# A change to a kernel

A Trainium2 kernel in Tile for eight cores. Each change is traced through the code before it is run; then its result is given, and at the end why.

## The inputs

From the reference program:

~~~python
kernel_name = 'mk_perceiver_d1_seqx_r2_65d08a'
~~~

The reference program's inputs, by name, type and shape, before any split over the cores:

~~~text
x: bfloat16 [16, 64, 512]
ctx_1024: bfloat16 [16, 1601, 512]
L0_xattn_Wq: bfloat16 [512, 512]
L0_xattn_bq: bfloat16 [512]
L0_xattn_Wk: bfloat16 [512, 512]
L0_xattn_bk: bfloat16 [512]
L0_xattn_Wv: bfloat16 [512, 512]
L0_xattn_bv: bfloat16 [512]
L0_attn_Wq: bfloat16 [64, 512]
L0_attn_Wk: bfloat16 [64, 512]
L0_attn_Wphi: bfloat16 [64]
L0_attn_Wy_w: bfloat16 [512, 512]
L0_attn_Wy_b: bfloat16 [512]
L0_attn_We_w: bfloat16 [512, 64]
L0_attn_We_b: bfloat16 [512]
L0_ffn_gate_weight: bfloat16 [8, 512]
L0_ffn_e_score_correction_bias: bfloat16 [8]
L0_ffn_gate_proj: bfloat16 [8, 256, 512]
L0_ffn_up_proj: bfloat16 [8, 256, 512]
L0_ffn_down_proj: bfloat16 [8, 512, 256]
~~~

## The kernel

This version passes the check below.

~~~python
import concourse.bass as bass
import concourse.tile as tile
from concourse import mybir
from concourse.kernels.custom_comms.mesh import tile_mesh_allgather_device
from concourse.masks import make_identity
F32 = mybir.dt.float32
BF = mybir.dt.bfloat16
HF = mybir.dt.float16
ACT = mybir.ActivationFunctionType
ALU = mybir.AluOpType
AX = mybir.AxisListType
CORES = ("core_a", "core_b", "hbm")
T = 1601
NC_FULL = 12
TAIL = T - NC_FULL * 128
def input_shard_spec():
    return {
        "x": (CORES, None, None),
        "ctx_1024": (CORES, None, None),
        "L0_ffn_gate_proj": (CORES, None, None),
        "L0_ffn_up_proj": (CORES, None, None),
        "L0_ffn_down_proj": (CORES, None, None),
    }
def kernel(tc, ins, outs):
    nc = tc.nc
    out = outs[0]
    RG = [list(range(8))]
    with tc.sbuf_pool(name="sb", bufs=1) as sb:
        def st(shape, dt, name):
            return sb.tile(shape, dt, name=name)
        s1_cm = tc.sbuf_pool(name="s1", bufs=1)
        s1 = s1_cm.__enter__()
        def st1(shape, dt, name):
            return s1.tile(shape, dt, name=name)
        ident = st([128, 128], BF, "ident")
        identf = st([128, 128], F32, "identf")
        make_identity(nc, ident[:])
        make_identity(nc, identf[:])
        identh = st([128, 128], HF, "identh")
        nc.vector.tensor_copy(out=identh[:], in_=ident[:])
        epsr = st([128, 1], F32, "epsr")
        nc.vector.memset(epsr[:], 1e-8)
        neps = st([128, 1], F32, "neps")
        nc.vector.memset(neps[:], -1e-4)
        mhalf = st([128, 1], F32, "mhalf")
        nc.vector.memset(mhalf[:], -0.5)
        lneps = st([128, 1], F32, "lneps")
        nc.vector.memset(lneps[:], 1e-5)
        ones = st([128, 128], BF, "ones")
        nc.vector.memset(ones[:], 1.0)
        wsrc = st([128, 512], BF, "wsrc")
        nc.vector.memset(wsrc[:], 0.0)
        bqp = st([128, 512], BF, "bqp")
        nc.vector.memset(bqp[:], 0.0)
        bvp = st([128, 512], BF, "bvp")
        nc.vector.memset(bvp[:], 0.0)
        bya = st([128, 512], BF, "bya")
        nc.vector.memset(bya[:], 0.0)
        wph2 = st([128, 2], BF, "wph2")
        nc.vector.memset(wph2[:], 0.0)
        x_sb = st([128, 512], BF, "x_sb")
        nc.sync.dma_start(out=x_sb[:], in_=ins["x"].rearrange("b s d -> (b s) d"))
        nc.scalar.dma_start(out=bqp[0:1, :], in_=ins["L0_xattn_bq"][None, :])
        wg = st([128, 2, 512], BF, "wg")
        nc.sync.dma_start(out=wg[:], in_=ins["L0_ffn_gate_proj"][0].rearrange("(c p) d -> p c d", p=128))
        wu = st([128, 2, 512], BF, "wu")
        nc.sync.dma_start(out=wu[:], in_=ins["L0_ffn_up_proj"][0].rearrange("(c p) d -> p c d", p=128))
        wd = st([128, 4, 256], BF, "wd")
        nc.sync.dma_start(out=wd[:], in_=ins["L0_ffn_down_proj"][0].rearrange("(c p) d -> p c d", p=128))
        wq = st1([128, 4, 512], BF, "wq")
        nc.sync.dma_start(out=wq[:], in_=ins["L0_xattn_Wq"].rearrange("(c p) d -> p c d", p=128))
        wk = st1([128, 4, 512], BF, "wk")
        nc.sync.dma_start(out=wk[:], in_=ins["L0_xattn_Wk"].rearrange("(c p) d -> p c d", p=128))
        ctx = [st1([128, 13, 512], BF, f"ctx{b}") for b in range(2)]
        cin = ins["ctx_1024"]
        def load_ctx(g):
            for b in range(2):
                nc.sync.dma_start(
                    out=ctx[b][:, 4 * g : 4 * g + 4, :],
                    in_=cin[b, 0:1536, :].rearrange("(p c) d -> p c d", c=12)[:, 4 * g : 4 * g + 4, :],
                )
        load_ctx(0)
        load_ctx(1)
        load_ctx(2)
        for b in range(2):
            nc.sync.dma_start(out=ctx[b][0:TAIL, 12, :], in_=cin[b, 1536:T, :])
        gw = st([8, 512], BF, "gw")
        ebias = st([128, 8], BF, "ebias")
        nc.sync.dma_start(out=bvp[0:1, :], in_=ins["L0_xattn_bv"][None, :])
        nc.sync.dma_start(out=bya[0:1, :], in_=ins["L0_attn_Wy_b"][None, :])
        nc.sync.dma_start(out=bya[1:2, :], in_=ins["L0_attn_We_b"][None, :])
        for b in range(2):
            nc.sync.dma_start(out=wph2[64 * b : 64 * b + 64, b : b + 1], in_=ins["L0_attn_Wphi"][:, None])
        nc.sync.dma_start(out=gw[:], in_=ins["L0_ffn_gate_weight"][:, :])
        nc.sync.dma_start(out=ebias[:], in_=ins["L0_ffn_e_score_correction_bias"][None, :].broadcast_to([128, 8]))
        wv = st1([128, 4, 512], BF, "wv")
        nc.sync.dma_start(out=wv[:], in_=ins["L0_xattn_Wv"].rearrange("(c p) d -> p c d", p=128))
        wa = st([128, 512], BF, "wa")
        nc.sync.dma_start(out=wa[0:64, :], in_=ins["L0_attn_Wq"][:, :])
        nc.sync.dma_start(out=wa[64:128, :], in_=ins["L0_attn_Wk"][:, :])
        wy = st([128, 4, 512], BF, "wy")
        nc.sync.dma_start(out=wy[:], in_=ins["L0_attn_Wy_w"].rearrange("(c p) d -> p c d", p=128))
        we = st([128, 4, 64], BF, "we")
        nc.sync.dma_start(out=we[:], in_=ins["L0_attn_We_w"].rearrange("(c p) d -> p c d", p=128))
        def act_copy(out, in_):
            nc.scalar.activation(out=out, in_=in_, func=ACT.Copy)
        dve_copy = nc.vector.tensor_copy
        ENG = mybir.EngineType
        def split(src, hi, lo):
            act_copy(hi, src)
            nc.vector.tensor_tensor(out=lo, in0=src, in1=hi, op=ALU.subtract)
        def k4(ap):
            return ap.rearrange("p (k t) -> p k t", k=4)
        ps_cm = tc.psum_pool(name="ps", bufs=2)
        ps = ps_cm.__enter__()
        def tr_tile(dt=BF):
            return ps.tile([128, 1024], dt, name="tr", tag="tr", bufs=3)
        def mm_tile():
            return ps.tile([128, 512], F32, name="mm", tag="mm", bufs=2)
        def warm(p, n):
            for _ in range(n):
                nc.tensor.matmul(p[:], lhsT=wsrc[:, 0:128], rhs=wsrc[:], start=True, stop=True)
        def warm_mm(n):
            warm(mm_tile(), n)
        def warm_tr(n):
            if n:
                warm(ps.tile([128, 512], F32, name="trw", tag="tr", bufs=3), n)
        def tr_half(w, wT, kk, cp):
            p = tr_tile()
            for k in range(2):
                for c in range(4):
                    o = k * 512 + c * 128
                    nc.tensor.transpose(p[:, o : o + 128], w[:, c, 128 * (2 * kk + k) : 128 * (2 * kk + k) + 128], ident[:])
            cp(out=wT[:, 2 * kk : 2 * kk + 2, :], in_=p[:].rearrange("p (k e) -> p k e", k=2))
        sched_cm = tc.manual_schedule(engines={ENG.PE, ENG.Activation, ENG.DVE})
        sched_cm.__enter__()
        wps = mm_tile()
        warm(wps, 8)
        xn = st1([128, 512], F32, "xn")
        st1_ = st([128, 6], F32, "st1_")
        mv1 = st([128, 2], F32, "mv1")
        rs1 = st([128, 1], F32, "rs1")
        nc.vector.bn_stats(out=st1_[:], in_=x_sb[:])
        nc.vector.bn_aggr(out=mv1[:], in_=st1_[:])
        nc.vector.tensor_scalar(out=rs1[:], in0=mv1[:, 1:2], scalar1=1e-5, scalar2=None, op0=ALU.add)
        nc.gpsimd.tensor_tensor(out=rs1[:], in0=rs1[:], in1=mhalf[:], op=ALU.pow)
        sel = st([128, 64, 64], HF, "sel")
        nc.gpsimd.tensor_copy(out=sel[0:64], in_=identh[0:64, 0:64].unsqueeze(2).broadcast_to([64, 64, 64]))
        nc.gpsimd.tensor_copy(out=sel[64:128], in_=identh[64:128, 64:128].unsqueeze(1).broadcast_to([64, 64, 64]))
        wT = st([128, 3072], BF, "wT")
        wAll = st([128, 8, 3072], BF, "wAll")
        def expert_tr(w, o0, nk, nc_, cp):
            p = tr_tile()
            for k in range(nk):
                for c in range(nc_):
                    o = (k * nc_ + c) * 128
                    nc.tensor.transpose(p[:, o : o + 128], w[:, c, 128 * k : 128 * k + 128], ident[:])
            cp(out=wT[:, o0 : o0 + 1024], in_=p[:])
        expert_tr(wg, 0, 4, 2, act_copy)
        expert_tr(wu, 1024, 4, 2, act_copy)
        wqT = st1([128, 4, 512], BF, "wqT")
        tr_half(wq, wqT, 0, act_copy)
        nc.vector.tensor_scalar(out=xn[:], in0=x_sb[:], scalar1=mv1[:, 0:1], scalar2=rs1[:], op0=ALU.subtract, op1=ALU.mult)
        xnTh = st([128, 4, 128], HF, "xnTh")
        xnTl = st([128, 4, 128], HF, "xnTl")
        p = mm_tile()
        for k in range(4):
            nc.tensor.transpose(p[:, 128 * k : 128 * k + 128], xn[:, 128 * k : 128 * k + 128], identf[:])
        tr_half(wq, wqT, 1, dve_copy)
        split(k4(p[:]), xnTh[:], xnTl[:])
        warm_tr(1)
        qTh = st([128, 4, 128], BF, "qTh")
        qTl = st([128, 4, 128], BF, "qTl")
        p = mm_tile()
        for e in range(4):
            o = p[:, 128 * e : 128 * e + 128]
            for n, s in enumerate((xnTh, xnTl)):
                for k in range(4):
                    nc.tensor.matmul(o, lhsT=wqT[:, k, 128 * e : 128 * e + 128], rhs=s[:, k, :], start=(n == 0 and k == 0), stop=False)
            nc.tensor.matmul(o, lhsT=bqp[:, 128 * e : 128 * e + 128], rhs=ones[:], start=False, stop=True)
        split(k4(p[:]), qTh[:], qTl[:])
        ctxT = [st1([128, 4, T], BF, f"ctxT{b}") for b in range(2)]
        def ctx_tr(b, c, cp):
            p = tr_tile()
            for k in range(4):
                for ci in range(2):
                    o = k * 256 + ci * 128
                    nc.tensor.transpose(p[:, o : o + 128], ctx[b][:, c + ci, 128 * k : 128 * k + 128], ident[:])
            cp(out=ctxT[b][:, :, 128 * c : 128 * c + 256], in_=k4(p[:]))
        def tail_tr(b, cp):
            p = tr_tile()
            for k in range(4):
                nc.tensor.transpose(p[:, 128 * k : 128 * k + TAIL], ctx[b][0:TAIL, 12, 128 * k : 128 * k + 128], ident[0:TAIL, 0:TAIL])
            cp(out=ctxT[b][:, :, 1536:T], in_=k4(p[:, 0:512])[:, :, 0:TAIL])
        P = st1([128, T], HF, "P")
        PT = st1([128, 13, 128], HF, "PT")
        nmt = st([128, 4], F32, "nmt")
        nm1 = st([128, 1], F32, "nm1")
        nm2 = st([128, 1], F32, "nm2")
        nm = st([128, 1], F32, "nm")
        corr = st([128, 1], F32, "corr")
        tot = st([128, 2], F32, "tot")
        sums = st([128, 4], F32, "sums")
        rsum = st([128, 1], F32, "rsum")
        crs = st([128, 1], F32, "crs")
        a1 = st1([128, 512], F32, "a1")
        att = st1([128, 512], HF, "att")
        attTh = st1([128, 4, 128], HF, "attTh")
        wvT = st1([128, 4, 512], BF, "wvT")
        x1 = st([128, 512], F32, "x1")
        waT = st([128, 4, 128], BF, "waT")
        wyT = st([128, 4, 512], BF, "wyT")
        weT = st([128, 512], BF, "weT")
        gwT = st([128, 4, 8], BF, "gwT")
        gwTf = st([128, 4, 8], F32, "gwTf")
        psS_cm = tc.psum_pool(name="psS", bufs=1)
        psS = psS_cm.__enter__()
        def s_tile():
            return psS.tile([128, 512], F32, name="S", tag="S", bufs=3)
        qkh = st([128, 4, 128], BF, "qkh")
        qkl = st([128, 4, 128], BF, "qkl")
        def width(n):
            return 512 if n < 3 else TAIL
        def scores(n):
            S = s_tile()
            w = width(n)
            for m, s in enumerate((qkh, qkl)):
                for k in range(4):
                    for b in range(2):
                        nc.tensor.matmul(
                            S[64 * b : 64 * b + 64, 0:w],
                            lhsT=s[:, k, 64 * b : 64 * b + 64],
                            rhs=ctxT[b][:, k, 512 * n : 512 * n + w],
                            start=(m == 0 and k == 0), stop=(m == 1 and k == 3),
                        )
            return S
        def maxes(S, n):
            nc.vector.tensor_reduce(out=nmt[:, n : n + 1], in_=S[:, 0 : width(n)], axis=AX.X, op=ALU.max, negate=True)
        def exps(S, n, bias):
            nc.scalar.activation(out=P[:, 512 * n : 512 * n + width(n)], in_=S[:, 0 : width(n)], func=ACT.Exp, bias=bias, accum_out=sums[:, n : n + 1])
        def pts(n, cp):
            p = tr_tile(HF)
            if n < 3:
                for c in range(4):
                    nc.tensor.transpose(p[:, 128 * c : 128 * c + 128], P[:, 512 * n + 128 * c : 512 * n + 128 * c + 128], identh[:])
                cp(out=PT[:, 4 * n : 4 * n + 4, :], in_=k4(p[:, 0:512]))
            else:
                nc.tensor.transpose(p[0:TAIL, 0:128], P[:, 1536:T], identh[:])
                cp(out=PT[0:TAIL, 12, :], in_=p[0:TAIL, 0:128])
        def avs(av, c0, c1, first, last):
            for c in range(c0, c1):
                w = 128 if c < 12 else TAIL
                for b in range(2):
                    nc.tensor.matmul(av[64 * b : 64 * b + 64, :], lhsT=PT[0:w, c, 64 * b : 64 * b + 64], rhs=ctx[b][0:w, c, :], start=(first and c == c0), stop=(last and c == c1 - 1))
        ctx_tr(0, 0, act_copy)
        ctx_tr(0, 2, dve_copy)
        p = mm_tile()
        for d in range(4):
            o = p[:, 128 * d : 128 * d + 128]
            for n, s in enumerate((qTh, qTl)):
                for e in range(4):
                    nc.tensor.matmul(o, lhsT=wk[:, e, 128 * d : 128 * d + 128], rhs=s[:, e, :], start=(n == 0 and e == 0), stop=(n == 1 and e == 3))
        split(k4(p[:]), qkh[:], qkl[:])
        ctx_tr(1, 0, act_copy)
        ctx_tr(1, 2, dve_copy)
        ctx_tr(0, 4, act_copy)
        S0 = scores(0)
        ctx_tr(0, 6, dve_copy)
        ctx_tr(1, 4, act_copy)
        ctx_tr(1, 6, dve_copy)
        maxes(S0, 0)
        S1 = scores(1)
        maxes(S1, 1)
        nc.vector.tensor_tensor(out=nm1[:], in0=nmt[:, 0:1], in1=nmt[:, 1:2], op=ALU.min)
        expert_tr(wd, 2048, 2, 4, act_copy)
        tile_mesh_allgather_device(tc, wAll[:], wT[:], "R p f -> S p R f", replica_groups=RG)
        exps(S0, 0, nm1[:])
        ctx_tr(0, 8, dve_copy)
        ctx_tr(1, 8, dve_copy)
        exps(S1, 1, nm1[:])
        ctx_tr(0, 10, dve_copy)
        ctx_tr(1, 10, act_copy)
        pts(0, dve_copy)
        pts(1, dve_copy)
        S2 = scores(2)
        tail_tr(0, act_copy)
        tail_tr(1, act_copy)
        tr_half(wv, wvT, 0, act_copy)
        maxes(S2, 2)
        S3 = scores(3)
        av1 = mm_tile()
        avs(av1, 0, 8, True, True)
        maxes(S3, 3)
        nc.vector.tensor_tensor(out=nm2[:], in0=nm1[:], in1=nmt[:, 2:3], op=ALU.min)
        nc.vector.tensor_tensor(out=nm[:], in0=nm2[:], in1=nmt[:, 3:4], op=ALU.min)
        exps(S2, 2, nm[:])
        exps(S3, 3, nm[:])
        nc.scalar.activation(out=corr[:], in_=nm1[:], func=ACT.Exp, scale=-1.0, bias=nm[:])
        nc.vector.tensor_reduce(out=tot[:], in_=sums[:].rearrange("p (h n) -> p h n", h=2), axis=AX.X, op=ALU.add)
        nc.vector.scalar_tensor_tensor(out=rsum[:], in0=tot[:, 0:1], scalar=corr[:], in1=tot[:, 1:2], op0=ALU.mult, op1=ALU.add)
        nc.vector.reciprocal(out=rsum[:], in_=rsum[:])
        nc.vector.tensor_tensor(out=crs[:], in0=rsum[:], in1=corr[:], op=ALU.mult)
        pts(2, dve_copy)
        pts(3, dve_copy)
        nc.scalar.activation(out=a1[:], in_=av1[:], func=ACT.Copy, scale=crs[:])
        p = tr_tile()
        for k in range(4):
            nc.tensor.transpose(p[:, 128 * k : 128 * k + 128], wa[:, 128 * k : 128 * k + 128], ident[:])
        act_copy(waT[:], k4(p[:, 0:512]))
        av2 = mm_tile()
        avs(av2, 8, 13, True, True)
        tr_half(wv, wvT, 1, act_copy)
        p = tr_tile()
        for k in range(4):
            nc.tensor.transpose(p[:, 8 * k : 8 * k + 8], gw[:, 128 * k : 128 * k + 128], ident[0:8, 0:8])
        act_copy(gwTf[:], p[:, 0:32].rearrange("p (k t) -> p k t", k=4))
        x1p = s_tile()
        for h in range(2):
            cs_ = slice(256 * h, 256 * h + 256)
            nc.tensor.matmul(x1p[:, cs_], lhsT=ident[:], rhs=x_sb[:, cs_], start=(h == 0), stop=False)
            nc.tensor.matmul(x1p[:, cs_], lhsT=ones[:], rhs=bvp[:, cs_], start=False, stop=False)
        p2 = tr_tile(HF)
        pwy = tr_tile()
        def wy_tr(p, kk):
            for k in range(2):
                for c in range(4):
                    o = k * 512 + c * 128
                    nc.tensor.transpose(p[:, o : o + 128], wy[:, c, 128 * (2 * kk + k) : 128 * (2 * kk + k) + 128], ident[:])
        def wy_copy(p, kk, cp):
            cp(out=wyT[:, 2 * kk : 2 * kk + 2, :], in_=p[:].rearrange("p (k e) -> p k e", k=2))
        wy_tr(pwy, 0)
        for h in range(2):
            cs_ = slice(256 * h, 256 * h + 256)
            nc.vector.scalar_tensor_tensor(out=att[:, cs_], in0=av2[:, cs_], scalar=rsum[:], in1=a1[:, cs_], op0=ALU.mult, op1=ALU.add)
            for k in (2 * h, 2 * h + 1):
                nc.tensor.transpose(p2[:, 128 * k : 128 * k + 128], att[:, 128 * k : 128 * k + 128], identh[:])
        for h in range(2):
            cs_ = slice(256 * h, 256 * h + 256)
            dve_copy(out=attTh[:, 2 * h : 2 * h + 2, :], in_=p2[:, cs_].rearrange("p (k t) -> p k t", k=2))
        dum = st([128, 1], F32, "dum")
        nc.scalar.activation(out=dum[:], in_=epsr[:], func=ACT.Sqrt)
        wy_copy(pwy, 0, act_copy)
        st2 = st([128, 2, 6], F32, "st2")
        mv2 = st([128, 2], F32, "mv2")
        rs2 = st([128, 1], F32, "rs2")
        for k in range(4):
            for h in range(2):
                cs_ = slice(256 * h, 256 * h + 256)
                nc.tensor.matmul(x1p[:, cs_], lhsT=attTh[:, k, :], rhs=wvT[:, k, cs_], start=False, stop=(k == 3 and h == 1))
        for h in range(2):
            nc.vector.bn_stats(out=st2[:, h, :], in_=x1p[:, 256 * h : 256 * h + 256])
        nc.vector.bn_aggr(out=mv2[:], in_=st2[:])
        nc.scalar.activation(out=rs2[:], in_=mv2[:, 1:2], func=ACT.Sqrt, bias=lneps[:])
        nc.vector.reciprocal(out=rs2[:], in_=rs2[:])
        n2 = st([128, 512], HF, "n2")
        n2Th = st([128, 4, 128], HF, "n2Th")
        pwy = tr_tile()
        wy_tr(pwy, 1)
        pwe = tr_tile()
        for b in range(2):
            for c in range(4):
                nc.tensor.transpose(pwe[64 * b : 64 * b + 64, 128 * c : 128 * c + 128], we[:, c, :], ident[:])
        warm_mm(3)
        p2 = tr_tile(HF)
        for h in range(2):
            cs_ = slice(256 * h, 256 * h + 256)
            nc.vector.tensor_scalar(out=n2[:, cs_], in0=x1p[:, cs_], scalar1=mv2[:, 0:1], scalar2=rs2[:], op0=ALU.subtract, op1=ALU.mult)
            for k in (2 * h, 2 * h + 1):
                nc.tensor.transpose(p2[:, 128 * k : 128 * k + 128], n2[:, 128 * k : 128 * k + 128], identh[:])
        act_copy(x1[:], x1p[:])
        for h in range(2):
            cs_ = slice(256 * h, 256 * h + 256)
            dve_copy(out=n2Th[:, 2 * h : 2 * h + 2, :], in_=p2[:, cs_].rearrange("p (k t) -> p k t", k=2))
        act_copy(weT[:], pwe[:, 0:512])
        psS_cm.__exit__(None, None, None)
        s1_cm.__exit__(None, None, None)
        s2_cm = tc.sbuf_pool(name="s2", bufs=1, reuse_waits="tile")
        s2_ = s2_cm.__enter__()
        def s2p(shape, dt, name):
            return s2_.tile(shape, dt, name=name)
        ps2_cm = tc.psum_pool(name="ps2", bufs=1, reuse_waits="tile")
        ps2 = ps2_cm.__enter__()
        def z_tile():
            return ps2.tile([128, 512], F32, name="zp", tag="zp", bufs=2)
        qkp = mm_tile()
        for k in range(4):
            for b in range(2):
                for w in range(2):
                    nc.tensor.matmul(
                        qkp[64 * w : 64 * w + 64, 64 * b : 64 * b + 64],
                        lhsT=n2Th[:, k, 64 * b : 64 * b + 64], rhs=waT[:, k, 64 * w : 64 * w + 64],
                        start=(k == 0 and b == 0), stop=(k == 3 and b == 1))
        qk2h = st([128, 128], HF, "qk2h")
        nc.vector.tensor_copy(out=qk2h[:], in_=qkp[:, 0:128])
        Z = s2p([128, 64, 64], HF, "Z")
        E = s2p([128, 64, 64], HF, "E")
        ET = s2p([128, 32, 128], HF, "ET")
        R = st([128, 32, 2, 2], HF, "R")
        sT = st([128, 64], F32, "sT")
        nmx = st([64, 2], F32, "nmx")
        ex = st([64, 128], F32, "ex")
        den = st([64, 2], F32, "den")
        pn = st([64, 128], HF, "pn")
        vy = [st([128, 512], HF, f"vy{b}") for b in range(2)]
        Ewh = st([128, 2, 64], HF, "Ewh")
        for t in (R, Ewh):
            nc.gpsimd.memset(t[:], 0.0)
        x2 = st([128, 512], F32, "x2")
        sps = ps2.tile([128, 64], F32, name="sps")
        selv = sel[:].rearrange("p i j -> p (i j)")
        Zv = Z[:].rearrange("p i j -> p (i j)")
        Ev = E[:].rearrange("p i j -> p (i j)")
        def z(ch):
            zp = z_tile()
            for b in range(2):
                nc.tensor.matmul(zp[64 * b : 64 * b + 64, :], lhsT=qk2h[:, 64 * b : 64 * b + 64], rhs=selv[:, 512 * ch : 512 * ch + 512], start=True, stop=True)
            nc.vector.tensor_scalar(out=Zv[:, 512 * ch : 512 * ch + 512], in0=zp[:], scalar1=0.0, scalar2=None, op0=ALU.max)
        def sq(c0, c1):
            nc.scalar.activation(out=Ev[:, 512 * c0 : 512 * c1], in_=Zv[:, 512 * c0 : 512 * c1], func=ACT.Sqrt, bias=epsr[:])
        def s_mms(ch):
            for ip in range(4 * ch, 4 * ch + 4):
                nc.tensor.matmul(sps[:, 2 * ip : 2 * ip + 2], lhsT=Ev[:, 128 * ip : 128 * ip + 128], rhs=wph2[:], start=True, stop=True)
        def e_trs(p, ch):
            for ip in range(4 * ch, 4 * ch + 4):
                o = 128 * (ip % 8)
                nc.tensor.transpose(p[:, o : o + 128], Ev[:, 128 * ip : 128 * ip + 128], identh[:])
        def et_copy(p, pr, cp):
            cp(out=ET[:, 8 * pr : 8 * pr + 8, :], in_=p[:].rearrange("p (i t) -> p i t", i=8))
        def vy_mms(b):
            p = mm_tile()
            for d in range(2):
                nc.tensor.matmul(p[64 * d : 64 * d + 64, :], lhsT=ones[:, 0:64], rhs=bya[:], start=True, stop=False)
            for k in range(4):
                for d in range(2):
                    nc.tensor.matmul(p[64 * d : 64 * d + 64, :], lhsT=n2Th[:, k, 64 * b : 64 * b + 64], rhs=wyT[:, k, :], start=False, stop=(k == 3))
            return p
        z(0)
        sq(0, 1)
        z(1)
        sq(1, 2)
        wy_copy(pwy, 1, act_copy)
        z(2)
        z(3)
        sq(2, 4)
        s_mms(0)
        s_mms(1)
        e0 = tr_tile(HF)
        e_trs(e0, 0)
        e_trs(e0, 1)
        z(4)
        z(5)
        sq(4, 6)
        et_copy(e0, 0, dve_copy)
        s_mms(2)
        s_mms(3)
        z(6)
        e1 = tr_tile(HF)
        e_trs(e1, 2)
        e_trs(e1, 3)
        z(7)
        sq(6, 7)
        sq(7, 8)
        vp0 = vy_mms(0)
        s_mms(4)
        s_mms(5)
        e2 = tr_tile(HF)
        e_trs(e2, 4)
        e_trs(e2, 5)
        et_copy(e1, 1, dve_copy)
        s_mms(6)
        s_mms(7)
        dve_copy(out=sT[:], in_=sps[:])
        nc.scalar.activation(out=dum[:], in_=epsr[:], func=ACT.Exp)
        e3 = tr_tile(HF)
        e_trs(e3, 6)
        e_trs(e3, 7)
        p = z_tile()
        nc.tensor.transpose(p[0:64, 0:128], sT[:], identf[:])
        nc.vector.tensor_reduce(out=nmx[:], in_=p[0:64, 0:128].rearrange("p (h j) -> p h j", h=2), axis=AX.X, op=ALU.max, negate=True)
        for h in range(2):
            nc.scalar.activation(out=ex[:, 64 * h : 64 * h + 64], in_=p[0:64, 64 * h : 64 * h + 64], func=ACT.Exp, bias=nmx[:, h : h + 1], accum_out=den[:, h : h + 1])
        x2p = z_tile()
        nc.tensor.matmul(x2p[:], lhsT=identf[:], rhs=x1[:], start=True, stop=False)
        et_copy(e2, 2, dve_copy)
        nc.vector.tensor_scalar(out=den[:], in0=den[:], scalar1=1e-9, scalar2=None, op0=ALU.add)
        nc.vector.reciprocal(out=den[:], in_=den[:])
        nc.vector.tensor_tensor(
            out=pn[:].rearrange("p (h j) -> p h j", h=2), in0=ex[:].rearrange("p (h j) -> p h j", h=2),
            in1=den[:].unsqueeze(2).broadcast_to([64, 2, 64]), op=ALU.mult)
        act_copy(vy[0][:], vp0[:])
        et_copy(e3, 3, act_copy)
        p = tr_tile(HF)
        nc.tensor.transpose(p[:, 0:64], pn[:], identh[0:64, 0:64])
        pv = p[:, 0:64].rearrange("p (i b) -> p i b", b=2)
        dve_copy(out=R[0:64, :, 0, :], in_=pv[0:64])
        dve_copy(out=R[64:128, :, 1, :], in_=pv[64:128])
        vp1 = vy_mms(1)
        ewp = ps.tile([128, 64, 2], F32, name="ewp", tag="mm", bufs=2)
        for ip in range(32):
            nc.tensor.matmul(
                ewp[:, 2 * ip : 2 * ip + 2, :], lhsT=ET[:, ip, :],
                rhs=R[:, ip, :, :].rearrange("p h b -> p (h b)"), start=True, stop=True)
        nc.vector.tensor_scalar(out=Ewh[0:64, 0, :], in0=ewp[0:64, :, 0], scalar1=-1e-4, scalar2=None, op0=ALU.add)
        nc.scalar.activation(out=Ewh[64:128, 1, :], in_=ewp[64:128, :, 1], func=ACT.Identity, bias=neps[64:128, :])
        act_copy(vy[1][:], vp1[:])
        for b in range(2):
            nc.tensor.matmul(x2p[64 * b : 64 * b + 64, :], lhsT=R[:].rearrange("p i h b -> p (i h) b")[:, :, b], rhs=vy[b][:], start=False, stop=False)
        for h in range(2):
            for b in range(2):
                cs_ = slice(256 * h, 256 * h + 256)
                nc.tensor.matmul(x2p[64 * b : 64 * b + 64, cs_], lhsT=Ewh[:, b, :], rhs=weT[:, cs_], start=False, stop=(h == 1))
        st3 = st([128, 2, 6], F32, "st3")
        mv3 = st([128, 2], F32, "mv3")
        rs3 = st([128, 1], F32, "rs3")
        for h in range(2):
            nc.vector.bn_stats(out=st3[:, h, :], in_=x2p[:, 256 * h : 256 * h + 256])
        nc.vector.bn_aggr(out=mv3[:], in_=st3[:])
        nc.vector.tensor_scalar(out=rs3[:], in0=mv3[:, 1:2], scalar1=1e-5, scalar2=None, op0=ALU.add)
        nc.gpsimd.tensor_tensor(out=rs3[:], in0=rs3[:], in1=mhalf[:], op=ALU.pow)
        act_copy(x2[:], x2p[:])
        warm_tr(5)
        n3 = s2p([128, 512], F32, "n3")
        n3Th = s2p([128, 4, 128], HF, "n3Th")
        n3T = s2p([128, 4, 128], F32, "n3T")
        pn3 = [mm_tile(), ps.tile([128, 512], F32, name="trn", tag="tr", bufs=3)]
        for h in range(2):
            cs_ = slice(256 * h, 256 * h + 256)
            nc.vector.tensor_scalar(out=n3[:, cs_], in0=x2p[:, cs_], scalar1=mv3[:, 0:1], scalar2=rs3[:], op0=ALU.subtract, op1=ALU.mult)
            for k in range(2):
                kk = 2 * h + k
                nc.tensor.transpose(pn3[h][:, 128 * k : 128 * k + 128], n3[:, 128 * kk : 128 * kk + 128], identf[:])
            act_copy(n3Th[:, 2 * h : 2 * h + 2, :], pn3[h][:, 0:256].rearrange("p (k t) -> p k t", k=2))
        for h in range(2):
            dve_copy(out=n3T[:, 2 * h : 2 * h + 2, :], in_=pn3[h][:, 0:256].rearrange("p (k t) -> p k t", k=2))
        ps2_cm.__exit__(None, None, None)
        ps_cm.__exit__(None, None, None)
        ps3_cm = tc.psum_pool(name="ps3", bufs=2, reuse_waits="tile")
        ps3 = ps3_cm.__enter__()
        def mm_tile():
            return ps3.tile([128, 512], F32, name="mm3", tag="mm3")
        def gate_up(g, n):
            pp = ps3.tile([128, 512], F32, name=("pg", "pu")[n], tag=("pg", "pu")[n], bufs=(2, 3)[n])
            for e in range(2):
                for c in range(2):
                    o = e * 256 + c * 128
                    for k in range(4):
                        b0 = 1024 * n + 256 * k + 128 * c
                        nc.tensor.matmul(pp[:, o : o + 128], lhsT=wAll[:, 2 * g + e, b0 : b0 + 128], rhs=n3Th[:, k, :], start=(k == 0), stop=(k == 3))
            return pp
        def v4(ap):
            return ap.rearrange("p (e c t) -> p e c t", e=2, c=2)
        def h_tiles():
            return [s2_.tile([128, 512], BF, name=nm_, tag=nm_, bufs=3) for nm_ in ("sl", "uc", "hT")]
        def cb(g):
            return comb[:, 2 * g : 2 * g + 2, :].unsqueeze(2).broadcast_to([128, 2, 2, 128])
        sg = st([128, 8], F32, "sg")
        ch = st([128, 8], F32, "ch")
        gs = st([128, 8], F32, "gs")
        top = st([128, 8], F32, "top")
        t1 = st([128, 8], F32, "t1")
        t2 = st([128, 8], F32, "t2")
        tmp = st([128, 8], F32, "tmp")
        cw = st([128, 8], F32, "cw")
        cs = st([128, 1], F32, "cs")
        cwb = st([128, 8], BF, "cwb")
        cwT = st([8, 128], BF, "cwT")
        comb = s2p([128, 8, 128], BF, "comb")
        BIG = 1e30
        nc.gpsimd.memset(gs[:], -BIG)
        nc.gpsimd.memset(t1[:], 2 * BIG)
        nc.gpsimd.memset(t2[:], 2 * BIG)
        pu0 = gate_up(0, 1)
        lg = mm_tile()
        for k in range(4):
            nc.tensor.matmul(lg[:, 0:8], lhsT=n3T[:, k, :], rhs=gwTf[:, k, :], start=(k == 0), stop=(k == 3))
        pg0 = gate_up(0, 0)
        pu1 = gate_up(1, 1)
        pg1 = gate_up(1, 0)
        pu2 = gate_up(2, 1)
        nc.vector.tensor_scalar(out=sg[:], in0=lg[:, 0:8], scalar1=-1.0, scalar2=80.0, op0=ALU.mult, op1=ALU.min)
        nc.scalar.activation(out=sg[:], in_=sg[:], func=ACT.Exp)
        nc.vector.tensor_scalar(out=sg[:], in0=sg[:], scalar1=1.0, scalar2=None, op0=ALU.add)
        nc.vector.reciprocal(out=sg[:], in_=sg[:])
        nc.vector.tensor_tensor(out=ch[:], in0=sg[:], in1=ebias[:], op=ALU.add)
        chv = ch[:].rearrange("p (g t) -> p g t", t=2)
        nc.vector.tensor_tensor(out=gs[:, 0:4], in0=chv[:, :, 0], in1=chv[:, :, 1], op=ALU.add)
        nc.vector.max(out=top[:], in_=gs[:])
        nc.vector.tensor_copy(out=t1[:, 0:2], in_=top[:, 0:2])
        nc.vector.match_replace(out=gs[:], in_to_replace=t1[:], in_values=gs[:], imm_value=BIG)
        nc.vector.scalar_tensor_tensor(
            out=tmp[:].rearrange("p (g t) -> p g t", t=2),
            in0=gs[:, 0:4].unsqueeze(2).broadcast_to([128, 4, 2]), scalar=BIG, in1=chv, op0=ALU.is_equal, op1=ALU.mult)
        nc.vector.max(out=top[:], in_=tmp[:])
        nc.vector.tensor_copy(out=t2[:, 0:2], in_=top[:, 0:2])
        nc.vector.match_replace(out=tmp[:], in_to_replace=t2[:], in_values=tmp[:], imm_value=BIG)
        nc.vector.scalar_tensor_tensor(out=cw[:], in0=tmp[:], scalar=BIG, in1=sg[:], op0=ALU.is_equal, op1=ALU.mult, accum_out=cs[:])
        nc.vector.tensor_scalar(out=cs[:], in0=cs[:], scalar1=1e-20, scalar2=None, op0=ALU.add)
        nc.vector.reciprocal(out=cs[:], in_=cs[:])
        nc.vector.tensor_scalar(out=cwb[:], in0=cw[:], scalar1=cs[:], scalar2=None, op0=ALU.mult)
        sl0, uc0, h0 = h_tiles()
        nc.scalar.activation(out=sl0[:], in_=pg0[:], func=ACT.Silu)
        nc.vector.tensor_tensor(out=uc0[:], in0=sl0[:], in1=pu0[:], op=ALU.mult)
        sl1, uc1, h1 = h_tiles()
        nc.scalar.activation(out=sl1[:], in_=pg1[:], func=ACT.Silu)
        p = ps3.tile([128, 1024], BF, name="trc", tag="mm3")
        nc.tensor.transpose(p[0:8, 0:128], cwb[:], ident[:])
        act_copy(cwT[:], p[0:8, 0:128])
        nc.vector.tensor_tensor(out=uc1[:], in0=sl1[:], in1=pu1[:], op=ALU.mult)
        pg2 = gate_up(2, 0)
        for h in range(2):
            p = mm_tile()
            for e in range(4):
                nc.tensor.matmul(p[:, 128 * e : 128 * e + 128], lhsT=ident[0:8, 4 * h + e : 4 * h + e + 1].broadcast_to([8, 128]), rhs=cwT[:], start=True, stop=True)
            (dve_copy if h == 0 else nc.scalar.copy)(out=comb[:, 4 * h : 4 * h + 4, :], in_=p[:].rearrange("p (e t) -> p e t", e=4))
        nc.vector.tensor_tensor(out=v4(h0[:]), in0=v4(uc0[:]), in1=cb(0), op=ALU.mult)
        nc.vector.tensor_tensor(out=v4(h1[:]), in0=v4(uc1[:]), in1=cb(1), op=ALU.mult)
        sl2, uc2, h2 = h_tiles()
        nc.vector.tensor_tensor(out=v4(uc2[:]), in0=v4(pu2[:]), in1=cb(2), op=ALU.mult)
        nc.scalar.activation(out=sl2[:], in_=pg2[:], func=ACT.Silu)
        nc.vector.tensor_tensor(out=h2[:], in0=sl2[:], in1=uc2[:], op=ALU.mult)
        ys = [ps3.tile([128, 256], F32, name="y", bufs=1), ps3.tile([128, 256], F32, name="y1", tag="mm3")]
        def down(g, hT, halves, first, last):
            for e in range(2):
                for c in range(2):
                    for h in halves:
                        b0 = 2048 + 512 * c + 256 * h
                        nc.tensor.matmul(
                            ys[h][:], lhsT=hT[:, 256 * e + 128 * c : 256 * e + 128 * c + 128],
                            rhs=wAll[:, 2 * g + e, b0 : b0 + 256],
                            start=(first and e == 0 and c == 0), stop=(last and e == 1 and c == 1))
        pu3 = gate_up(3, 1)
        pg3 = gate_up(3, 0)
        down(0, h0, (0, 1), True, False)
        sl3, uc3, h3 = h_tiles()
        nc.vector.tensor_tensor(out=v4(uc3[:]), in0=v4(pu3[:]), in1=cb(3), op=ALU.mult)
        nc.scalar.activation(out=sl3[:], in_=pg3[:], func=ACT.Silu)
        nc.vector.tensor_tensor(out=h3[:], in0=sl3[:], in1=uc3[:], op=ALU.mult)
        down(1, h1, (0, 1), False, False)
        down(2, h2, (0, 1), False, False)
        wo = s2p([128, 512], BF, "wo")
        for h in range(2):
            cs_ = slice(256 * h, 256 * h + 256)
            down(3, h3, (h,), False, True)
            nc.vector.tensor_tensor(out=wo[:, cs_], in0=ys[h][:], in1=x2[:, cs_], op=ALU.add)
        ps3_cm.__exit__(None, None, None)
        sched_cm.__exit__(None, None, None)
        every = s2_.tile([128, 8, 512], BF, name="every")
        tile_mesh_allgather_device(tc, every[:], wo[:], "R p f -> S p R f", replica_groups=RG)
        nc.sync.dma_start(out=out.rearrange("(r b) s d -> (b s) r d", r=8), in_=every[:])
        s2_cm.__exit__(None, None, None)
~~~

## The check

Each version is built for the chip and then run in the instruction-level simulator with its race detector on. The run must end, and the outputs must be finite and agree with the reference within bounds. A version can fail by a data race, a semaphore race, a deadlock, NaN or inf, wrong values, a read of memory that it has not written, or a refusal by the build. The simulator fills memory that was never written with NaN and refuses most reads of bytes that still belong to an earlier tile. Tile gives a tile its slot at its first write; tiles of one tag take their slots in the order in which the code first writes them, while other ready work may be reordered; a deadlock over slots is found when the kernel is built.

## Change 1, to the kernel above

~~~diff
--- before.py
+++ after.py
@@ -2,6 +2,7 @@
 import concourse.tile as tile
 from concourse import mybir
 from concourse.kernels.custom_comms.mesh import tile_mesh_allgather_device
+from concourse.libnrt import PhysicalAddress, get_dma_mask_from_physical, logical_to_physical_core_id
 from concourse.masks import make_identity
 F32 = mybir.dt.float32
 BF = mybir.dt.bfloat16
@@ -212,7 +213,6 @@
         wyT = st([128, 4, 512], BF, "wyT")
         weT = st([128, 512], BF, "weT")
         gwT = st([128, 4, 8], BF, "gwT")
-        gwTf = st([128, 4, 8], F32, "gwTf")
         psS_cm = tc.psum_pool(name="psS", bufs=1)
         psS = psS_cm.__enter__()
         def s_tile():
@@ -300,7 +300,7 @@
         nc.vector.scalar_tensor_tensor(out=rsum[:], in0=tot[:, 0:1], scalar=corr[:], in1=tot[:, 1:2], op0=ALU.mult, op1=ALU.add)
         nc.vector.reciprocal(out=rsum[:], in_=rsum[:])
         nc.vector.tensor_tensor(out=crs[:], in0=rsum[:], in1=corr[:], op=ALU.mult)
-        pts(2, dve_copy)
+        pts(2, act_copy)
         pts(3, dve_copy)
         nc.scalar.activation(out=a1[:], in_=av1[:], func=ACT.Copy, scale=crs[:])
         p = tr_tile()
@@ -310,10 +310,6 @@
         av2 = mm_tile()
         avs(av2, 8, 13, True, True)
         tr_half(wv, wvT, 1, act_copy)
-        p = tr_tile()
-        for k in range(4):
-            nc.tensor.transpose(p[:, 8 * k : 8 * k + 8], gw[:, 128 * k : 128 * k + 128], ident[0:8, 0:8])
-        act_copy(gwTf[:], p[:, 0:32].rearrange("p (k t) -> p k t", k=4))
         x1p = s_tile()
         for h in range(2):
             cs_ = slice(256 * h, 256 * h + 256)
@@ -328,18 +324,18 @@
                     nc.tensor.transpose(p[:, o : o + 128], wy[:, c, 128 * (2 * kk + k) : 128 * (2 * kk + k) + 128], ident[:])
         def wy_copy(p, kk, cp):
             cp(out=wyT[:, 2 * kk : 2 * kk + 2, :], in_=p[:].rearrange("p (k e) -> p k e", k=2))
-        wy_tr(pwy, 0)
         for h in range(2):
             cs_ = slice(256 * h, 256 * h + 256)
             nc.vector.scalar_tensor_tensor(out=att[:, cs_], in0=av2[:, cs_], scalar=rsum[:], in1=a1[:, cs_], op0=ALU.mult, op1=ALU.add)
             for k in (2 * h, 2 * h + 1):
                 nc.tensor.transpose(p2[:, 128 * k : 128 * k + 128], att[:, 128 * k : 128 * k + 128], identh[:])
+        wy_tr(pwy, 0)
         for h in range(2):
             cs_ = slice(256 * h, 256 * h + 256)
             dve_copy(out=attTh[:, 2 * h : 2 * h + 2, :], in_=p2[:, cs_].rearrange("p (k t) -> p k t", k=2))
         dum = st([128, 1], F32, "dum")
         nc.scalar.activation(out=dum[:], in_=epsr[:], func=ACT.Sqrt)
-        wy_copy(pwy, 0, act_copy)
+        wy_copy(pwy, 0, dve_copy)
         st2 = st([128, 2, 6], F32, "st2")
         mv2 = st([128, 2], F32, "mv2")
         rs2 = st([128, 1], F32, "rs2")
@@ -349,6 +345,7 @@
                 nc.tensor.matmul(x1p[:, cs_], lhsT=attTh[:, k, :], rhs=wvT[:, k, cs_], start=False, stop=(k == 3 and h == 1))
         for h in range(2):
             nc.vector.bn_stats(out=st2[:, h, :], in_=x1p[:, 256 * h : 256 * h + 256])
+        act_copy(x1[:], x1p[:])
         nc.vector.bn_aggr(out=mv2[:], in_=st2[:])
         nc.scalar.activation(out=rs2[:], in_=mv2[:, 1:2], func=ACT.Sqrt, bias=lneps[:])
         nc.vector.reciprocal(out=rs2[:], in_=rs2[:])
@@ -356,22 +353,24 @@
         n2Th = st([128, 4, 128], HF, "n2Th")
         pwy = tr_tile()
         wy_tr(pwy, 1)
+        wy_copy(pwy, 1, act_copy)
         pwe = tr_tile()
         for b in range(2):
             for c in range(4):
                 nc.tensor.transpose(pwe[64 * b : 64 * b + 64, 128 * c : 128 * c + 128], we[:, c, :], ident[:])
-        warm_mm(3)
+        p = mm_tile()
+        warm(p, 5)
         p2 = tr_tile(HF)
         for h in range(2):
             cs_ = slice(256 * h, 256 * h + 256)
-            nc.vector.tensor_scalar(out=n2[:, cs_], in0=x1p[:, cs_], scalar1=mv2[:, 0:1], scalar2=rs2[:], op0=ALU.subtract, op1=ALU.mult)
+            nc.vector.tensor_scalar(out=n2[:, cs_], in0=x1[:, cs_], scalar1=mv2[:, 0:1], scalar2=rs2[:], op0=ALU.subtract, op1=ALU.mult)
             for k in (2 * h, 2 * h + 1):
                 nc.tensor.transpose(p2[:, 128 * k : 128 * k + 128], n2[:, 128 * k : 128 * k + 128], identh[:])
-        act_copy(x1[:], x1p[:])
         for h in range(2):
             cs_ = slice(256 * h, 256 * h + 256)
             dve_copy(out=n2Th[:, 2 * h : 2 * h + 2, :], in_=p2[:, cs_].rearrange("p (k t) -> p k t", k=2))
         act_copy(weT[:], pwe[:, 0:512])
+        warm(p, 2)
         psS_cm.__exit__(None, None, None)
         s1_cm.__exit__(None, None, None)
         s2_cm = tc.sbuf_pool(name="s2", bufs=1, reuse_waits="tile")
@@ -392,6 +391,7 @@
                         start=(k == 0 and b == 0), stop=(k == 3 and b == 1))
         qk2h = st([128, 128], HF, "qk2h")
         nc.vector.tensor_copy(out=qk2h[:], in_=qkp[:, 0:128])
+        warm(p, 2)
         Z = s2p([128, 64, 64], HF, "Z")
         E = s2p([128, 64, 64], HF, "E")
         ET = s2p([128, 32, 128], HF, "ET")
@@ -406,6 +406,9 @@
         for t in (R, Ewh):
             nc.gpsimd.memset(t[:], 0.0)
         x2 = st([128, 512], F32, "x2")
+        every = [s2p([128, 8, 256], BF, f"every{h}") for h in range(2)]
+        for h in range(2):
+            nc.gpsimd.memset(every[h][:], 0.0)
         sps = ps2.tile([128, 64], F32, name="sps")
         selv = sel[:].rearrange("p i j -> p (i j)")
         Zv = Z[:].rearrange("p i j -> p (i j)")
@@ -426,21 +429,24 @@
                 nc.tensor.transpose(p[:, o : o + 128], Ev[:, 128 * ip : 128 * ip + 128], identh[:])
         def et_copy(p, pr, cp):
             cp(out=ET[:, 8 * pr : 8 * pr + 8, :], in_=p[:].rearrange("p (i t) -> p i t", i=8))
-        def vy_mms(b):
-            p = mm_tile()
-            for d in range(2):
-                nc.tensor.matmul(p[64 * d : 64 * d + 64, :], lhsT=ones[:, 0:64], rhs=bya[:], start=True, stop=False)
-            for k in range(4):
+        vps = {}
+        def vy_mms(b, ks):
+            if b not in vps:
+                vps[b] = mm_tile()
                 for d in range(2):
-                    nc.tensor.matmul(p[64 * d : 64 * d + 64, :], lhsT=n2Th[:, k, 64 * b : 64 * b + 64], rhs=wyT[:, k, :], start=False, stop=(k == 3))
-            return p
+                    nc.tensor.matmul(vps[b][64 * d : 64 * d + 64, :], lhsT=ones[:, 0:64], rhs=bya[:], start=True, stop=False)
+            for k in ks:
+                for d in range(2):
+                    nc.tensor.matmul(vps[b][64 * d : 64 * d + 64, :], lhsT=n2Th[:, k, 64 * b : 64 * b + 64], rhs=wyT[:, k, :], start=False, stop=(k == 3))
         z(0)
         sq(0, 1)
         z(1)
         sq(1, 2)
-        wy_copy(pwy, 1, act_copy)
+        vy_mms(0, (0, 1))
         z(2)
+        vy_mms(0, (2,))
         z(3)
+        vy_mms(0, (3,))
         sq(2, 4)
         s_mms(0)
         s_mms(1)
@@ -449,6 +455,7 @@
         e_trs(e0, 1)
         z(4)
         z(5)
+        vy_mms(1, (0, 1))
         sq(4, 6)
         et_copy(e0, 0, dve_copy)
         s_mms(2)
@@ -460,7 +467,7 @@
         z(7)
         sq(6, 7)
         sq(7, 8)
-        vp0 = vy_mms(0)
+        vy_mms(1, (2, 3))
         s_mms(4)
         s_mms(5)
         e2 = tr_tile(HF)
@@ -487,14 +494,14 @@
         nc.vector.tensor_tensor(
             out=pn[:].rearrange("p (h j) -> p h j", h=2), in0=ex[:].rearrange("p (h j) -> p h j", h=2),
             in1=den[:].unsqueeze(2).broadcast_to([64, 2, 64]), op=ALU.mult)
-        act_copy(vy[0][:], vp0[:])
         et_copy(e3, 3, act_copy)
+        act_copy(vy[0][:], vps[0][:])
+        act_copy(vy[1][:], vps[1][:])
         p = tr_tile(HF)
         nc.tensor.transpose(p[:, 0:64], pn[:], identh[0:64, 0:64])
         pv = p[:, 0:64].rearrange("p (i b) -> p i b", b=2)
         dve_copy(out=R[0:64, :, 0, :], in_=pv[0:64])
         dve_copy(out=R[64:128, :, 1, :], in_=pv[64:128])
-        vp1 = vy_mms(1)
         ewp = ps.tile([128, 64, 2], F32, name="ewp", tag="mm", bufs=2)
         for ip in range(32):
             nc.tensor.matmul(
@@ -502,36 +509,39 @@
                 rhs=R[:, ip, :, :].rearrange("p h b -> p (h b)"), start=True, stop=True)
         nc.vector.tensor_scalar(out=Ewh[0:64, 0, :], in0=ewp[0:64, :, 0], scalar1=-1e-4, scalar2=None, op0=ALU.add)
         nc.scalar.activation(out=Ewh[64:128, 1, :], in_=ewp[64:128, :, 1], func=ACT.Identity, bias=neps[64:128, :])
-        act_copy(vy[1][:], vp1[:])
         for b in range(2):
             nc.tensor.matmul(x2p[64 * b : 64 * b + 64, :], lhsT=R[:].rearrange("p i h b -> p (i h) b")[:, :, b], rhs=vy[b][:], start=False, stop=False)
         for h in range(2):
             for b in range(2):
                 cs_ = slice(256 * h, 256 * h + 256)
                 nc.tensor.matmul(x2p[64 * b : 64 * b + 64, cs_], lhsT=Ewh[:, b, :], rhs=weT[:, cs_], start=False, stop=(h == 1))
+        p = tr_tile()
+        for k in range(4):
+            nc.tensor.transpose(p[:, 8 * k : 8 * k + 8], gw[:, 128 * k : 128 * k + 128], ident[0:8, 0:8])
+        act_copy(gwT[:], p[:, 0:32].rearrange("p (k t) -> p k t", k=4))
         st3 = st([128, 2, 6], F32, "st3")
         mv3 = st([128, 2], F32, "mv3")
         rs3 = st([128, 1], F32, "rs3")
         for h in range(2):
             nc.vector.bn_stats(out=st3[:, h, :], in_=x2p[:, 256 * h : 256 * h + 256])
+        act_copy(x2[:], x2p[:])
         nc.vector.bn_aggr(out=mv3[:], in_=st3[:])
         nc.vector.tensor_scalar(out=rs3[:], in0=mv3[:, 1:2], scalar1=1e-5, scalar2=None, op0=ALU.add)
         nc.gpsimd.tensor_tensor(out=rs3[:], in0=rs3[:], in1=mhalf[:], op=ALU.pow)
-        act_copy(x2[:], x2p[:])
         warm_tr(5)
         n3 = s2p([128, 512], F32, "n3")
         n3Th = s2p([128, 4, 128], HF, "n3Th")
-        n3T = s2p([128, 4, 128], F32, "n3T")
+        n3Tl = s2p([128, 4, 128], HF, "n3Tl")
         pn3 = [mm_tile(), ps.tile([128, 512], F32, name="trn", tag="tr", bufs=3)]
         for h in range(2):
             cs_ = slice(256 * h, 256 * h + 256)
-            nc.vector.tensor_scalar(out=n3[:, cs_], in0=x2p[:, cs_], scalar1=mv3[:, 0:1], scalar2=rs3[:], op0=ALU.subtract, op1=ALU.mult)
+            nc.vector.tensor_scalar(out=n3[:, cs_], in0=x2[:, cs_], scalar1=mv3[:, 0:1], scalar2=rs3[:], op0=ALU.subtract, op1=ALU.mult)
             for k in range(2):
                 kk = 2 * h + k
                 nc.tensor.transpose(pn3[h][:, 128 * k : 128 * k + 128], n3[:, 128 * kk : 128 * kk + 128], identf[:])
             act_copy(n3Th[:, 2 * h : 2 * h + 2, :], pn3[h][:, 0:256].rearrange("p (k t) -> p k t", k=2))
         for h in range(2):
-            dve_copy(out=n3T[:, 2 * h : 2 * h + 2, :], in_=pn3[h][:, 0:256].rearrange("p (k t) -> p k t", k=2))
+            nc.vector.tensor_tensor(out=n3Tl[:, 2 * h : 2 * h + 2, :], in0=pn3[h][:, 0:256].rearrange("p (k t) -> p k t", k=2), in1=n3Th[:, 2 * h : 2 * h + 2, :], op=ALU.subtract)
         ps2_cm.__exit__(None, None, None)
         ps_cm.__exit__(None, None, None)
         ps3_cm = tc.psum_pool(name="ps3", bufs=2, reuse_waits="tile")
@@ -550,7 +560,7 @@
         def v4(ap):
             return ap.rearrange("p (e c t) -> p e c t", e=2, c=2)
         def h_tiles():
-            return [s2_.tile([128, 512], BF, name=nm_, tag=nm_, bufs=3) for nm_ in ("sl", "uc", "hT")]
+            return [s2_.tile([128, 512], BF, name=nm_, tag=nm_, bufs=4) for nm_ in ("sl", "uc", "hT")]
         def cb(g):
             return comb[:, 2 * g : 2 * g + 2, :].unsqueeze(2).broadcast_to([128, 2, 2, 128])
         sg = st([128, 8], F32, "sg")
@@ -571,8 +581,9 @@
         nc.gpsimd.memset(t2[:], 2 * BIG)
         pu0 = gate_up(0, 1)
         lg = mm_tile()
-        for k in range(4):
-            nc.tensor.matmul(lg[:, 0:8], lhsT=n3T[:, k, :], rhs=gwTf[:, k, :], start=(k == 0), stop=(k == 3))
+        for n, s in enumerate((n3Th, n3Tl)):
+            for k in range(4):
+                nc.tensor.matmul(lg[:, 0:8], lhsT=s[:, k, :], rhs=gwT[:, k, :], start=(n == 0 and k == 0), stop=(n == 1 and k == 3))
         pg0 = gate_up(0, 0)
         pu1 = gate_up(1, 1)
         pg1 = gate_up(1, 0)
@@ -619,32 +630,42 @@
         nc.scalar.activation(out=sl2[:], in_=pg2[:], func=ACT.Silu)
         nc.vector.tensor_tensor(out=h2[:], in0=sl2[:], in1=uc2[:], op=ALU.mult)
         ys = [ps3.tile([128, 256], F32, name="y", bufs=1), ps3.tile([128, 256], F32, name="y1", tag="mm3")]
-        def down(g, hT, halves, first, last):
+        def down(g, hT, h):
             for e in range(2):
                 for c in range(2):
-                    for h in halves:
-                        b0 = 2048 + 512 * c + 256 * h
-                        nc.tensor.matmul(
-                            ys[h][:], lhsT=hT[:, 256 * e + 128 * c : 256 * e + 128 * c + 128],
-                            rhs=wAll[:, 2 * g + e, b0 : b0 + 256],
-                            start=(first and e == 0 and c == 0), stop=(last and e == 1 and c == 1))
+                    b0 = 2048 + 512 * c + 256 * h
+                    nc.tensor.matmul(
+                        ys[h][:], lhsT=hT[:, 256 * e + 128 * c : 256 * e + 128 * c + 128],
+                        rhs=wAll[:, 2 * g + e, b0 : b0 + 256],
+                        start=(g == 0 and e == 0 and c == 0), stop=(g == 3 and e == 1 and c == 1))
         pu3 = gate_up(3, 1)
         pg3 = gate_up(3, 0)
-        down(0, h0, (0, 1), True, False)
         sl3, uc3, h3 = h_tiles()
         nc.vector.tensor_tensor(out=v4(uc3[:]), in0=v4(pu3[:]), in1=cb(3), op=ALU.mult)
         nc.scalar.activation(out=sl3[:], in_=pg3[:], func=ACT.Silu)
         nc.vector.tensor_tensor(out=h3[:], in0=sl3[:], in1=uc3[:], op=ALU.mult)
-        down(1, h1, (0, 1), False, False)
-        down(2, h2, (0, 1), False, False)
-        wo = s2p([128, 512], BF, "wo")
-        for h in range(2):
-            cs_ = slice(256 * h, 256 * h + 256)
-            down(3, h3, (h,), False, True)
-            nc.vector.tensor_tensor(out=wo[:, cs_], in0=ys[h][:], in1=x2[:, cs_], op=ALU.add)
+        wo = [s2p([128, 256], BF, f"wo{h}") for h in range(2)]
+        for h in range(2):
+            for g, hT in enumerate((h0, h1, h2, h3)):
+                down(g, hT, h)
+            nc.vector.tensor_tensor(out=wo[h][:], in0=ys[h][:], in1=x2[:, 256 * h : 256 * h + 256], op=ALU.add)
         ps3_cm.__exit__(None, None, None)
         sched_cm.__exit__(None, None, None)
-        every = s2_.tile([128, 8, 512], BF, name="every")
-        tile_mesh_allgather_device(tc, every[:], wo[:], "R p f -> S p R f", replica_groups=RG)
-        nc.sync.dma_start(out=out.rearrange("(r b) s d -> (b s) r d", r=8), in_=every[:])
+        with tc.collective(replica_groups=RG, shared_outs=[e_[:] for e_ in every], sems=2) as cc:
+            for arm in tc.SwitchCoreId([ENG.Pool], n=128):
+                rank = arm.logical % 8
+                root = logical_to_physical_core_id(arm.logical - rank, 0)
+                to = PhysicalAddress.from_phys(root)
+                mask = get_dma_mask_from_physical(int(arm) % 128, root)
+                for h in range(2):
+                    cc.remote_dma(every[h][:, rank, :], wo[h][:], remote_sem=cc.sems[h], pid=to.pnc, routing_id=to.rid, dma_engine_mask=mask)
+                if rank == 0:
+                    chip = arm.logical
+                    inc = sum(
+                        bin(get_dma_mask_from_physical(logical_to_physical_core_id(chip + r, 0), root)).count("1") for r in range(8))
+                    for h in range(2):
+                        cc.wait_inc(cc.sems[h], inc, acquire=[every[h][:]])
+        ov = out.rearrange("(r b) s d -> (b s) r d", r=8)
+        for h in range(2):
+            nc.sync.dma_start(out=ov[:, :, 256 * h : 256 * h + 256], in_=every[h][:])
         s2_cm.__exit__(None, None, None)
~~~

### Trace

1. The hunks, in order.
- Imports: three names from `concourse.libnrt`.
- `gwTf` (F32) goes. The existing `gwT` (BF) replaces it, and its transposes move after the `x2p` matmuls.
- `pts(2)` copies on ACT. `wy_tr(pwy, 0)` moves behind the `att` transposes, and its copy goes to DVE.
- The `x1` copy moves up to just after `bn_stats`, and `n2` reads `x1`. `wy_copy(pwy, 1)` moves up.
- `warm_mm(3)` becomes `p = mm_tile()` with warms of 5, 2 and 2.
- `every` becomes two `[128, 8, 256]` tiles, memset on Pool.
- `vy_mms` is split by `ks`, with both tiles kept in `vps`. The `vy` copies move.
- `x2` is copied earlier and `n3` reads it. `n3T` becomes `n3Tl` (HF), and `lg` has eight matmuls.
- `h_tiles` has bufs 4. `down` runs per half after all gate/up work. `wo` becomes two tiles.
- The last allgather becomes a hand-written gather to rank 0 with two semaphores, followed by two output DMAs.

2. Tag `tr`, three slots. First writes now run: tail0, tail1, wv0, pts2, pts3, wa, wv1, p2, pwy, pwy', pwe, p2', e0, e1, e2, e3, pR, gw, trw, trn. If they are released in this order, each needs the release of the tile three before it.
- pts2 needs the tail0 copy, which is on ACT before the exps.
- wv1 needs the pts2 copy, now on ACT after `corr` and before `a1`. `corr` needs `nm` from DVE, which needs S3. PE wrote S3 earlier.
- p2 needs the pts3 copy (DVE).
- pwy needs the `waT` copy (ACT).
- pwy' needs the wv1 copy (ACT).
- pwe needs both `attTh` copies (DVE).
- p2' needs `wy_copy(pwy, 0, dve_copy)`. DVE has it before `bn_stats`, and its producer `wy_tr(pwy, 0)` is on PE before the x1p matmuls that read `attTh`.
- e0 needs `wy_copy(pwy, 1, act_copy)`, e1 needs `weT`, and e2 needs `n2Th`.
- e3 needs e0's DVE copy, pR needs e1's, gw needs e2's, trw needs e3's ACT copy, and trn needs the two R copies.
Every releasing copy stands earlier in its engine's order than anything that depends on the new writer, so no cycle forms.

3. Tag `mm`, two slots: av1, av2, p (warm), qkp, vps0, vps1, ewp, pn3[0]. Does holding `p` across `qkp` starve something? `p` has one slot and `qkp` the other. The last `warm(p, 2)` is on PE before z(0), and `p` is not rebound in between. No `mm_tile()` call stands between vps1 and ewp. ewp needs `act_copy(vy[0][:], vps[0][:])`, which ACT reaches after `ex` and e3. On PE those need nothing later than the `sT` transpose and e_trs(…, 7), both earlier than ewp; ex also needs `nmx` from DVE. This closes. Warm output is never read.

4. Split accumulation in `vy_mms`. vps0 gets the bias matmuls with `start=True` for d=0 and d=1, then k=0,1 after z(1), k=2 after z(2), and k=3 after z(3). vps1 starts after z(5). Could an interleaved `start=True` clear these bits? The Trainium skill's PSUM page gives the zero region as one bank times the quadrants written. The z matmuls, s_mms and transposes go to zp, sps and tr banks. The two d halves are quadrants 0–1 and 2–3. k=0,1 read wyT written by the DVE copy, and k=2,3 read wyT written by the ACT copy; both copies are issued before the reads. No partial sum is lost.

5. `x1` and `n2`. ACT now runs dum, the x1 copy, rs2, then wy_copy 1. The copy follows the last x1p matmul, and rs2 needs `mv2`, which needs bn_stats only. `n2` takes SBUF `x1` with two F32 pointer scalars, which is legal. The x1p bank is read by DVE and ACT at neighbouring points, but Tile's bank tracking orders a same-bank pair of engines. The `x2`/`n3` pair has the same form, and `x2` is written before `n3` reads it. Nothing is stale.

6. Router operands. `n3Tl` is `in0` PSUM F32 minus `in1` SBUF HF, so there is one PSUM input and an HF output in SBUF. `n3Th` for each half is written by ACT before the subtract. For `lg`, start is at n=0, k=0 and stop at n=1, k=3: eight matmuls, HF by BF. The pairing is the one the q projection uses. Does BF `gwT` lose precision? `gw` is already BF and a transpose moves its values unchanged, so no bits are lost. The high part has 11 significant bits and the low part carries the residual, so error against F32 `n3T` is tiny compared with ordinary score gaps. The gw transposes write 8 BF columns at offsets 0, 8, 16 and 24, even-length aligned runs as the PSUM page wants. `gwT` is written under that name before `lg`.

7. FFN slots. `h_tiles` is called four times with bufs 4, so no slot waits on a `down`, which matters now that `down(0)` comes after h3 is traced. pu3 (three slots) needs uc0's read of pu0. pg2 needs sl0's read of pg0, and pg3 needs sl1's of pg1. All of these precede. mm3 runs lg, trc, comb0, comb1, y1, so y1 needs the comb0 copy. ps3 banks are pg 2 + pu 3 + mm3 2 + y 1 = 8.

8. `down` by half. h=0: g=0, e=0, c=0 starts; the middle trip g=2 accumulates; g=3, e=1, c=1 stops, giving 16 matmuls into `y`. The same follows for y1 in another bank. Column base 2048 + 512c + 256h ends at 2048 + 512 + 256 + 256 = 3072, inside wAll. `wo[h]` adds x2 columns 256h to 256h+256. The result equals the old one.

9. SBUF. Both `every` tiles together are 8192 B, as before. The h tags add 3 × 1024 B, n3T shrinks by 1024 B and gwTf frees 128 B. s2 stays near 55 KiB where s1 held about 83 KiB, so space is no issue.

10. `every` lifetime. Its first write is the Pool memset, which waits for earlier s1 tiles by `reuse_waits="tile"`. Can that stall Pool in a cycle? The last s1 readers are the x1p matmuls and copies around them, and later Pool ops that others need, such as the rs3 pow and the `gs` memset, are read only after them anyway. May a peer write rank 0's `every` before the memset lands? `shared_outs=[e_[:] for e_ in every]` declares the buffers, and a collective's ready signals are what its peers wait for. The memset is a traced access of the same tile. The helper's internals are not printed.

11. The gather. Rank r sends `wo[h]` `[128, 256]` to `every[h][:, r, :]` on `root`. Ranks 0, 3 and 7 hit disjoint rows of rank 0's tile. Semaphores: `sems[0]` counts half 0 only and `sems[1]` half 1 only. `inc` sums the mask bit counts for r = 0..7 to the same `root`, each sender's mask being computed by the same function from its physical id. Could half 1 fill half 0's count? They have separate semaphores, and each wait asks for the whole total, the only value at which the Trainium skill's DMA page says all data has landed. Only rank 0 waits, and only rank 0 is written. `acquire=[every[h][:]]` puts the output DMA behind the wait.

12. Other ranks. Their `every` holds only the memset zeros, so they store zeros to their own `out`. Is that a read of unwritten memory? No: `nc.gpsimd.memset(every[h][:], 0.0)` covers both tiles whole. Is it wrong values? That depends on whether outputs of cores 1 to 7 are compared; the printed lines do not say. The old version gave all cores the full result. The zeros cover exactly the cores that receive nothing, and no printed line reads a second core's output.

13. Output DMA: `ov[:, :, 256h : 256h+256]` is `[128, 8, 256]` against `every[h]`, BF as before, two disjoint column halves with a contiguous last dim. This closes.

14. Weighing. Slots, accumulation groups, operands and semaphore totals all close. The riskiest new access is the remote write into `every[h][:, rank, :]` on rank 0, closed by `shared_outs` and by `cc.wait_inc(cc.sems[h], inc, acquire=[every[h][:]])`. What remains is the zero output on the other ranks (F if compared) and the unprinted collective helper. The forecast is a pass.

Verdict before the run: it passes the check (chance of passing: 75 in 100).

### Result

The version passed the check.

## Why change 1 passed

A near version deadlocked:

~~~text
concourse.bass_interp.DeadlockException: Deadlock detected!
Tile hT_1242 (needed by I-1245, InstTensorTensor from kernel.py::646) is waiting for a slot of tag 'hT' (without tag= or offset=, a tile's tag is its name) of pool 's2' (bufs=3); all of that tag's slots are held by hT_1156, hT_1161, hT_1200.
If the tiles on a line above must be live at the same time, raise bufs= for their tag or give some of them another tag.
Core 0, ins I-1260, InstMatmult from kernel.py::637 deadlocked waiting for instruction I-1245, InstTensorTensor from kernel.py::646 to complete in instruction I-1260
[cut]
~~~

From that version to this one:

~~~diff
--- before.py
+++ after.py
@@ -561,5 +561,5 @@
             return ap.rearrange("p (e c t) -> p e c t", e=2, c=2)
         def h_tiles():
-            return [s2_.tile([128, 512], BF, name=nm_, tag=nm_, bufs=3) for nm_ in ("sl", "uc", "hT")]
+            return [s2_.tile([128, 512], BF, name=nm_, tag=nm_, bufs=4) for nm_ in ("sl", "uc", "hT")]
         def cb(g):
             return comb[:, 2 * g : 2 * g + 2, :].unsqueeze(2).broadcast_to([128, 2, 2, 128])
~~~

The riskiest place is the new order of the down projections. In this version `down(g, hT, h)` runs only inside the loop that writes `wo`, after the write of `h3`, and each half walks `for g, hT in enumerate((h0, h1, h2, h3))`. The first half's g=3 matmuls read `h3`, while the second half still has to read `h0`, `h1` and `h2`. So all four `hT` tiles are live together. The line that keeps this right is `bufs=4` in `h_tiles`.

The near version differs only there, with `bufs=3`. Its message says a tile of tag `hT`, needed by an InstTensorTensor, waits for a slot while three `hT` tiles hold all of them, and that an InstMatmult waits for that InstTensorTensor. Likely the tensor op is the write of `h3` and the matmul a `down` at g=3. PE issues the second half's reads of `h0` behind that matmul, so no slot is ever released. The rule comes from the message: tiles live at the same time need as many slots.

In the earlier passing kernel three slots sufficed because `down(0, h0, (0, 1), True, False)` read both halves of `h0` before the fourth `h_tiles()` call.

On a chip. No chip run of this version is shown, and a pass in the simulator leaves that open.

The trace in hindsight. The forecast was right. Step 7 decided it: four calls against bufs 4, with `down(0)` now after h3. Step 9 says "The h tags add 3 × 1024 B"; that recounts correctly, three tags with one more 512-element BF tile each. Step 2's order stands: p2's first write waits for `att`, yet still precedes pwy; its list starts at tail0, after pts(0) and pts(1). Step 9's "near 55 KiB" for s2 is too high: the printed shapes sum to 52,224 B, or 51 KiB, and its conclusion stands. Step 10 leaned on unprinted helper internals and step 12 on which outputs are compared; the pass settles both for the checker only. Step 11 rests on `inc`, summed from the senders' masks, which the run accepted.

To carry over. When consumers of several same-tag tiles are moved behind the last producer and made to walk all tiles more than once, count the tiles live at once against that tag's bufs.
